# A change to a kernel

A Trainium2 kernel in raw Bass. Each change is traced through the code before it is run; then its result is given, and at the end why.

## The inputs

From the reference program:

~~~python
kernel_name = 'mk_seq_postln_d2_jaxref_r8_a7a0d8'
~~~

The reference program's inputs, by name, type and shape:

~~~text
L0_attn_x: float32 [4, 512, 128]
L0_attn_w_qkv: float32 [128, 3072]
L0_attn_b_qkv: float32 [3072]
L0_attn_w_out: float32 [1024, 128]
L0_attn_b_out: float32 [128]
L0_ffn_norm_g: float32 [128]
L0_ffn_norm_b: float32 [128]
L0_ffn_slot_g: float32 [128]
L0_ffn_slot_b: float32 [128]
L0_ffn_scale: float32 [1]
L0_ffn_slot_embeds: float32 [16, 64, 128]
L0_ffn_Wg: float32 [16, 128, 256]
L0_ffn_bg: float32 [16, 256]
L0_ffn_Wu: float32 [16, 128, 256]
L0_ffn_bu: float32 [16, 256]
L0_ffn_Wd: float32 [16, 256, 128]
L0_ffn_bd: float32 [16, 128]
L1_attn_Wq: float32 [128, 128]
L1_attn_bq: float32 [128]
L1_attn_Wkv_down: float32 [128, 32]
L1_attn_bkv_down: float32 [32]
L1_attn_Wkv_up: float32 [32, 256]
L1_attn_bkv_up: float32 [256]
L1_attn_Wo: float32 [128, 128]
L1_attn_bo: float32 [128]
L1_ffn_gate_w: float32 [128, 8]
L1_ffn_w_gate: float32 [8, 128, 352]
L1_ffn_w_up: float32 [8, 128, 352]
L1_ffn_w_down: float32 [8, 352, 128]
~~~

## The kernel

This version passes the check below. Parts that the changes do not touch are left out, as marked.

~~~python
import numpy as np
from contextlib import ExitStack
import concourse.bass as bass
from concourse import mybir
F32 = mybir.dt.float32
F32R = mybir.dt.float32r
I32 = mybir.dt.int32
U32 = mybir.dt.uint32
ALU = mybir.AluOpType
ACT = mybir.ActivationFunctionType
AX = mybir.AxisListType
P = 128
B, T, D = 4, 512, 128
NB = T // P
NT = B * NB
H0, HD0 = 16, 64
E0, S0, F0 = 16, 64, 256
ST = E0 * S0 // P
H1, HD1, LAT = 16, 8, 32
G1 = 4
HG = H1 // G1
# ... lines 22 to 25 left out
def wait(eng, sem, value):
    if not isinstance(value, int) or value > 0:
        eng.wait_ge(sem, value)
# ... lines 29 to 31 left out
    def wait(self, eng, n):
        if n > 0:
            eng.wait_ge(self.sem, self.base + n)
    def done(self, n):
        self.base += n
class Phase:
# ... lines 38 to 41 left out
    def ps(self, name, shape, dt=F32):
        return self.stack.enter_context(self.nc.psum_tensor(f"{self.tag}_{name}", shape, dt))
# ... lines 44 to 49 left out
def pipeline(eng, stages, per, iters):
    for u in range(per):
        for stage, lag in stages:
            if u >= lag:
                stage(0, u - lag)
    with eng.Fori(1, iters) as i:
        for u in range(per):
            for stage, lag in stages:
                stage(i if u >= lag else i - 1, (u - lag) % per)
    for u in range(max(lag for _, lag in stages)):
        for stage, lag in stages:
            if u < lag:
                stage(iters - 1, per + u - lag)
def transpose_tokens(nc, tag, sems, src, dst, ident, tiles=NT):
    s_t, s_c = sems["turned"], sems["turn_copied"]
    with Phase(nc, tag) as ph:
        pt = [ph.ps(f"pt{k}", [P, T]) for k in range(2)]
        with nc.Block() as block:
# ... lines 68 to 75 left out
            def _(v):
                for b in range(tiles // NB):
                    s_t.wait(v, b + 1)
                    nc.vector.tensor_copy(dst[:, b * T:(b + 1) * T], pt[b % 2][:, :]).then_inc(s_c.sem, 1)
    s_t.done(tiles // NB)
    s_c.done(tiles // NB)
class Norm:
    def __init__(self, nc, ph, sems, src, dst, tiles, epsc, gain=None, shift=None, scale=None):
        self.nc, self.sems, self.src, self.dst, self.tiles, self.epsc = nc, sems, src, dst, tiles, epsc
# ... lines 85 to 87 left out
    def vector(self, v):
        nc, sems, src, dst, tiles, stats, mv = self.nc, self.sems, self.src, self.dst, self.tiles, self.stats, self.mv
        for t in range(tiles):
            nc.vector.bn_stats(stats[:, t, :], src[:, t, :]).then_inc(sems["stats"].sem, 1)
# ... lines 92 to 97 left out
        for t in range(tiles):
            nc.vector.tensor_scalar(dst[:, t, :], src[:, t, :], mv[:, t, 0:1], self.rstd[:, t:t + 1],
                                    ALU.subtract, ALU.mult).then_inc(sems["normed"].sem, 1)
        if self.gain is not None:
            sems["normed"].wait(v, tiles)
            wide = [P, tiles, D]
            nc.vector.tensor_tensor(dst[:, :, :], dst[:, :, :], self.gain.unsqueeze(1).broadcast_to(wide),
                                    ALU.mult).then_inc(sems["gained"].sem, 1)
            sems["gained"].wait(v, 1)
            nc.vector.tensor_tensor(dst[:, :, :], dst[:, :, :], self.shift.unsqueeze(1).broadcast_to(wide),
                                    ALU.add).then_inc(sems["shifted"].sem, 1)
            if self.scale is not None:
                sems["shifted"].wait(v, 1)
                nc.vector.tensor_scalar(dst[:, :, :], dst[:, :, :], self.scale[:, 0:1], None, ALU.mult).then_inc(sems["scaled"].sem, 1)
    def scalar(self, a):
        self.sems["mean_var"].wait(a, self.tiles)
        self.nc.scalar.activation(self.std[:, :], self.mv[:, :, 1], ACT.Sqrt,
                                  bias=self.epsc[:, 0:1]).then_inc(self.sems["std"].sem, 1)
# ... lines 116 to 120 left out
def norm_rows(nc, tag, sems, src, dst, tiles, epsc, gain=None, shift=None, out=None):
    s_x, s_out = sems["normed"], sems["out"]
    with Phase(nc, tag) as ph:
        norm = Norm(nc, ph, sems, src, dst, tiles, epsc, gain, shift)
        with nc.Block() as block:
# ... lines 126 to 131 left out
            if out is not None:
                @block.sync
                def _(sp):
                    for b in range(B):
                        s_x.wait(sp, NB * (b + 1))
                        sp.dma_start(out[b].rearrange("(n p) d -> p n d", p=P),
                                     dst[:, b * NB:(b + 1) * NB, :]).then_inc(s_out.sem, 16)
                    s_out.wait(sp, 16 * B)
    norm.done()
def preamble(nc, a, sems, x_nat, xT, ident, mask, ones, epsc, jobs, rows, sc, se, seT, w, posT, posb, wo, bo, QKV, small,
             s_w, s_wo, s_own, s_1):
    with Phase(nc, "pre") as ph:
        rows_in = [ph.sb(f"rows{k}", [P, P]) for k in range(len(jobs))]
        XT = [ph.ps(f"xt{k}", [P, T]) for k in range(NB)]
        CT = [ph.ps(f"ct{k}", [P, P]) for k in range(2)]
        s_id, s_x, s_rows, s_f, s_t, s_c, s_ct, s_cc, s_set, s_b8, s_z, s_pb, s_st, s_sc, s_pos = (ph.sem(n) for n in (
            "ident_in", "x_in", "rows_in_", "slots_in", "turned", "copied", "columns_", "columns_out", "set", "scaled",
            "zeros", "posb_", "slots_turned", "slots_out", "positions"))
        norm = Norm(nc, ph, sems, se, se, ST, epsc, rows[:, 2, :], rows[:, 3, :], sc)
        def key_rows(e, half):
            part = slice(half * HD0, (half + 1) * HD0)
            for k in range(2):
                h = H0 + 8 * k + 4 * half
                e.tensor_tensor(posb[part, k, :, :], posT[part, None, :].broadcast_to([HD0, 4, T]),
                                jobs[0][3][part, h:h + 4].unsqueeze(2).broadcast_to([HD0, 4, T]), ALU.add).then_inc(s_pb, 1)
        with nc.Block() as block:
            @block.sync
            def _(sp):
                sp.dma_start(ident[:, :], a["ident"]).then_inc(s_id, 16)
# ... lines 161 to 164 left out
                sp.dma_start(bo[:, :], a["L0_attn_b_out"][None, :].broadcast_to([P, D])).then_inc(s_pos, 16)
                w_c = a["L0_attn_w_qkv"].rearrange("p (h c d) -> p c h d", h=H0, c=3)
# ... lines 167 to 173 left out
                for t in range(2):
                    for par in range(2):
                        sp.dma_start(QKV[t][HD0:HD0 + GT, par, :, :].rearrange("p t h -> p (t h)"), a["own"][t]).then_inc(s_own, 16)
            @block.scalar
            def _(act):
                for k, (parts, r, n, dst) in enumerate(jobs):
                    for r0, c0, src in parts:
                        act.dma_start(rows_in[k][r0:r0 + src.shape[0], c0:c0 + src.shape[1]], src).then_inc(s_rows, 16)
                act.dma_start(se[:, :, :], a["L0_ffn_slot_embeds"].rearrange("(t q) s d -> (q s) t d", q=2)).then_inc(s_f, 16)
                act.dma_start(sc[:, :], a["L0_ffn_scale"][None, :].broadcast_to([P, 1])).then_inc(s_f, 16)
                for k, n in enumerate(("norm_g", "norm_b", "slot_g", "slot_b")):
                    act.dma_start(rows[:, k, :], a["L0_ffn_" + n][None, :].broadcast_to([P, D])).then_inc(s_f, 16)
                norm.scalar(act)
                act.dma_start(mask[:, :], a["mask"]).then_inc(s_1, 16)
                for dst, src in small:
                    act.dma_start(dst, src).then_inc(s_1, 16)
            @block.gpsimd
            def _(g):
                for t in QKV:
                    nc.gpsimd.memset(t[HD0:P, :, :, :], 0.0).then_inc(s_z, 1)
                g.wait_ge(s_pos, 32)
                g.wait_ge(s_cc, 1)
                key_rows(nc.gpsimd, 1)
            @block.tensor
            def _(pe):
                pe.wait_ge(s_id, 16)
                pe.wait_ge(s_x, 16 * B)
                for b in range(B):
                    for n in range(NB):
                        last = nc.tensor.transpose(XT[b][:, n * P:(n + 1) * P], x_nat[:, b * NB + n, :], ident[:, :])
                    last.then_inc(s_t, 1)
                pe.wait_ge(s_rows, 16 * sum(len(j[0]) for j in jobs))
                for k, (parts, r, n, dst) in enumerate(jobs):
                    wait(pe, s_cc, k - 1)
                    nc.tensor.transpose(CT[k % 2][0:n, 0:r], rows_in[k][0:r, 0:n], ident[0:r, 0:r]).then_inc(s_ct, 1)
                sems["scaled"].wait(pe, 1)
                for b in range(ST // NB):
                    for n in range(NB):
                        last = nc.tensor.transpose(XT[b][:, n * P:(n + 1) * P], se[:, b * NB + n, :], ident[:, :])
                    last.then_inc(s_st, 1)
            @block.vector
            def _(v):
                nc.vector.memset(ones[:, :], 1.0 / T).then_inc(s_set, 1)
                nc.vector.memset(epsc[:, :], EPS).then_inc(s_set, 1)
                for b in range(B):
                    v.wait_ge(s_t, b + 1)
                    nc.vector.tensor_copy(xT[:, b * T:(b + 1) * T], XT[b][:, :]).then_inc(s_c, 1)
                for k, (parts, r, n, dst) in enumerate(jobs):
                    v.wait_ge(s_ct, k + 1)
                    nc.vector.tensor_copy(dst[0:n, 0:r], CT[k % 2][0:n, 0:r]).then_inc(s_cc, 1)
                bias = jobs[0][3]
                v.wait_ge(s_cc, 1)
                nc.vector.tensor_scalar(bias[:, 0:H0], bias[:, 0:H0], HD0 ** -0.5, None, ALU.mult).then_inc(s_b8, 1)
                v.wait_ge(s_pos, 32)
                key_rows(nc.vector, 0)
                nc.vector.tensor_tensor(x_nat[:, :, :], x_nat[:, :, :], bo[:, None, :].broadcast_to([P, NT, D]), ALU.add)
                v.wait_ge(s_f, 96)
                norm.vector(v)
                for b in range(ST // NB):
                    v.wait_ge(s_st, b + 1)
                    nc.vector.tensor_copy(seT[:, b * T:(b + 1) * T], XT[b][:, :]).then_inc(s_sc, 1)
    norm.done()
GT = P // H0
GC = P // GT
NOT_OWN = -2.0 ** 100
def attention0(nc, x_nat, xT, ident, w, bias, wo, posb, QKV, s_w, s_wo, s_own):
    SL = 4 * NB
    L_S, L_R, L_T, L_PV, L_O, L_Y = 4, 5, 6, 7, 8, 9
    with Phase(nc, "a0") as ph:
        V = ph.sb("vrows", [P, 8, 4, HD0])
        PR = ph.sb("probs", [P, 4, 4, P])
        PT = ph.sb("probsT", [P, 2, 4, P])
        OT = ph.sb("oT", [P, 2, P, H0 // 2])
        nmax, sums, rsum = (ph.sb(n, [P, 4, 4]) for n in ("nmax", "sums", "rsum"))
        PJ = [ph.ps(f"proj{k}", [P, 4, P]) for k in range(2)]
        SC = [ph.ps(f"scores{k}", [P, 4, P]) for k in range(2)]
        TB, VB, OB, Y = (ph.ps(n, [P, 4, P]) for n in ("turned", "vturned", "outT", "y"))
        s_pj, s_pe, s_S, s_mx, s_e, s_r, s_n = (ph.sem(n) for n in ("projected", "proj_in", "scored", "maxed", "exped", "recip", "normed"))
        s_vt, s_vc, s_T, s_tc, s_pv, s_oa, s_od, s_y, s_x = (
            ph.sem(n) for n in ("vturned_", "v_in", "turned_", "copied", "pv", "o_a", "o_d", "y_", "x"))
        def project(i, u):
            q, s = u // 4, u % 4
            if s == 3:
                return
            for k in range(2):
                m = 6 * q + 2 * s + k
                wait(nc.tensor, s_pe, 2 * (i * 24 + m - 1))
                for j in range(4):
                    last = nc.tensor.matmul(PJ[k][:, j, :], w[:, s, 4 * k + j, :, :].rearrange("p h d -> p (h d)"),
                                            xT[:, bass.ds(i * T + q * P, P)], start=True, stop=True)
                last.then_inc(s_pj, 1)
        def group(t, u, n):
            q, s = u // 4, u % 4
            at = (4 * s + n) * GT
            return t[:, q % 2, at:at + GT, :].rearrange("p t h -> p (t h)")
        def turn_v(i, u):
            q, s = u // 4, u % 4
            if s == 0:
                wait(nc.tensor, s_pe, 2 * (i * 24 + 6 * q + 6))
            wait(nc.tensor, s_vc, i * SL + u)
            for n in range(4):
                last = nc.tensor.transpose(VB[:, n, :], group(QKV[2], u, n), ident[:, :])
            last.then_inc(s_vt, 1)
        def scores(i, u):
            wait(nc.tensor, s_e, i * SL + u - 1)
            for n in range(4):
                last = nc.tensor.matmul(SC[u % 2][:, n, :], group(QKV[0], u, n), group(QKV[1], u, n), start=True, stop=True)
            last.then_inc(s_S, 1)
        def turn(i, u):
            wait(nc.tensor, s_n, i * SL + u + 1)
            wait(nc.tensor, s_tc, i * SL + u)
            for n in range(4):
                last = nc.tensor.transpose(TB[:, n, :], PR[:, u % 4, n, :], ident[:, :])
            last.then_inc(s_T, 1)
        def pv(i, u):
            wait(nc.tensor, s_tc, i * SL + u + 1)
            wait(nc.tensor, s_vc, i * SL + u + 1)
            wait(nc.tensor, s_oa, i * SL + u)
            wait(nc.tensor, s_od, i * SL + u)
            for n in range(4):
                last = nc.tensor.matmul(OB[0:HD0, n, :], V[:, u % 8, n, :], PT[:, u % 2, n, :], start=True, stop=True)
            last.then_inc(s_pv, 1)
        def out_proj(i, u):
            q, s = u // 4, u % 4
            if s < 3:
                return
            wait(nc.tensor, s_oa, i * SL + u + 1)
            wait(nc.tensor, s_od, i * SL + u + 1)
            wait(nc.tensor, s_x, i * NB + q)
            for m in range(H0 // 2):
                last = nc.tensor.matmul(Y[:, 0, :], OT[:, q % 2, :, m], wo[:, m, :], start=(m == 0), stop=(m == H0 // 2 - 1))
            last.then_inc(s_y, 1)
        def proj_in(i, u):
            q, s = u // 4, u % 4
            if s == 3:
                return
            n = i * SL + 4 * q - 4
            wait(nc.vector, s_vt if s == 2 else s_S, n)
            for k in range(2):
                wait(nc.vector, s_pj, i * 24 + 6 * q + 2 * s + k + 1)
                for half in range(2):
                    rows = slice(half * HD0, (half + 1) * HD0)
                    h = 8 * k + 4 * half
                    out = QKV[s][0:HD0, q % 2, :, h:h + 4].rearrange("p t h -> p h t")
                    if s == 1:
                        last = nc.vector.tensor_tensor(out, PJ[k][rows, :, :], posb[rows, k, :, q * P:(q + 1) * P], ALU.add)
                    else:
                        last = nc.vector.scalar_tensor_tensor(
                            out=out, in0=PJ[k][rows, :, :], scalar=HD0 ** -0.5 if s == 0 else 1.0,
                            in1=bias[rows, s * H0 + h:s * H0 + h + 4].unsqueeze(2).broadcast_to([HD0, 4, P]),
                            op0=ALU.mult, op1=ALU.add)
                    last.then_inc(s_pe, 1)
        def neg_max(i, u):
            wait(nc.vector, s_S, i * SL + u + 1)
            wait(nc.vector, s_e, i * SL + u - 3)
            nc.vector.tensor_reduce(nmax[:, u % 4, :], SC[u % 2][:, :, :], AX.X, ALU.max, negate=True).then_inc(s_mx, 1)
        def recip(i, u):
            wait(nc.vector, s_e, i * SL + u + 1)
            wait(nc.vector, s_n, i * SL + u - 3)
            nc.vector.reciprocal(rsum[:, u % 4, :], sums[:, u % 4, :]).then_inc(s_r, 1)
        def o_rows(u, par):
            q, s = u // 4, u % 4
            dst = OT[par * HD0:(par + 1) * HD0, q % 2, 4 * s * GT:(4 * s + 4) * GT, :]
            src = OB[0:HD0, :, :].rearrange("p n (t m r) -> p (n t) m r", t=GT, r=2)[:, :, :, par]
            return dst, src
        def o_free(eng, i, u):
            q, s = u // 4, u % 4
            if s == 0:
                wait(eng, s_y, i * NB + q - 1)
        def o_out_v(i, u):
            wait(nc.vector, s_pv, i * SL + u + 1)
            wait(nc.vector, s_oa, i * SL + u + 1)
            dst, src = o_rows(u, 1)
            o_free(nc.vector, i, u)
            nc.vector.tensor_copy(dst, src).then_inc(s_od, 1)
        def add(i, u):
            q, s = u // 4, u % 4
            if s < 3:
                return
            wait(nc.vector, s_y, i * NB + q + 1)
            x = x_nat[:, bass.ds(i * NB + q, 1), :].rearrange("p o d -> p (o d)")
            nc.vector.tensor_tensor(x, Y[:, 0, :], x, ALU.add).then_inc(s_x, 1)
        def exps(i, u):
            wait(nc.scalar, s_mx, i * SL + u + 1)
            wait(nc.scalar, s_r, i * SL + u - 3)
            wait(nc.scalar, s_T, i * SL + u - 3)
            for n in range(4):
                last = nc.scalar.activation(PR[:, u % 4, n, :], SC[u % 2][:, n, :], ACT.Exp,
                                            bias=nmax[:, u % 4, n:n + 1], accum_out=sums[:, u % 4, n:n + 1])
            last.then_inc(s_e, 1)
        def v_in(i, u):
            wait(nc.scalar, s_vt, i * SL + u + 1)
            wait(nc.scalar, s_pv, i * SL + u - 7)
            nc.scalar.activation(V[:, u % 8, :, :], VB[:, :, 0:HD0], ACT.Copy).then_inc(s_vc, 1)
        def copy_turned(i, u):
            wait(nc.scalar, s_T, i * SL + u + 1)
            wait(nc.scalar, s_pv, i * SL + u - 1)
            nc.scalar.activation(PT[:, u % 2, :, :], TB[:, :, :], ACT.Copy).then_inc(s_tc, 1)
        def o_out_a(i, u):
            wait(nc.scalar, s_pv, i * SL + u + 1)
            dst, src = o_rows(u, 0)
            o_free(nc.scalar, i, u)
            nc.scalar.activation(dst, src, ACT.Copy).then_inc(s_oa, 1)
        def normalise(i, u):
            wait(nc.gpsimd, s_r, i * SL + u + 1)
            pr = PR[:, u % 4, :, :]
            nc.gpsimd.tensor_tensor(pr, pr, rsum[:, u % 4, :].unsqueeze(2).broadcast_to([P, 4, P]), ALU.mult).then_inc(s_n, 1)
        with nc.Block() as block:
            @block.tensor
            def _(pe):
                pe.wait_ge(s_w, 16 * 12)
                pe.wait_ge(s_own, 16 * 4)
                pe.wait_ge(s_wo, 16)
                pipeline(pe, [(turn_v, L_S), (scores, L_S), (turn, L_T), (project, 0), (pv, L_PV), (out_proj, L_Y)], SL, B)
            @block.vector
            def _(v):
                pipeline(v, [(o_out_v, L_O), (neg_max, L_S), (recip, L_R), (proj_in, 0), (add, L_Y)], SL, B)
            @block.scalar
            def _(a):
                pipeline(a, [(o_out_a, L_O), (v_in, L_S), (exps, L_S), (copy_turned, L_T)], SL, B)
            @block.gpsimd
            def _(g):
# ... lines 396 to 401 stand in the diff
        DT = ph.sb("dispatchT", [P, 2, NB, P])
        nmax, sums, rsum = (ph.sb(n, [P, 2, 1]) for n in ("nmax", "sums", "rsum"))
        LG = [ph.ps(f"logits{k}", [P, T]) for k in range(2)]
        TB = [ph.ps(f"turned{k}", [P, NB, P]) for k in range(2)]
# ... lines 406 to 473 stand in the diff
    with Phase(nc, "e0") as ph:
        wg, wu = ph.sb("wg", [P, R, F0]), ph.sb("wu", [P, R, F0])
        wd = ph.sb("wd", [P, R, KF, D])
        bdb = ph.sb("bd", [P, ST, D])
        h, hu = ph.sb("h", [P, 2, KF, C]), ph.sb("hu", [P, 2, KF, C])
        G = [ph.ps(f"gate{k}", [P, KF, C]) for k in range(2)]
        U = [ph.ps(f"up{k}", [P, KF, C]) for k in range(2)]
        EO = [ph.ps(f"out{k}", [P, B, D]) for k in range(2)]
        s_w = [ph.sem(f"weights{q}") for q in range(R)]
        s_bd, s_g, s_h, s_m, s_d, s_o = (ph.sem(n) for n in ("bd_in", "gated", "gelu", "times", "down", "out_"))
        def load(sp, i, q):
            e = i * R + q
            sp.dma_start(wg[:, q, :], Wg[bass.ds(e, 1)].rearrange("o d f -> d (o f)")).then_inc(s_w[q], 16)
            sp.dma_start(wu[:, q, :], Wu[bass.ds(e, 1)].rearrange("o d f -> d (o f)")).then_inc(s_w[q], 16)
            sp.dma_start(wd[:, q, :, :], Wd[bass.ds(e, 1)].rearrange("o (k p) n -> p (o k) n", p=P)).then_inc(s_w[q], 16)
        def gate_up(i, u):
            n = i * R + u
            wait(nc.tensor, s_w[u], (i + 1) * 48)
            wait(nc.tensor, s_m, n - 1)
            for bank, ww in ((G, wg), (U, wu)):
                for k in range(KF):
                    last = nc.tensor.matmul(bank[u % 2][:, k, :].rearrange("p (b s) -> p b s", b=B),
                                            ww[:, u, k * P:(k + 1) * P],
                                            slotsT[:, :, bass.ds(n * S0, S0)], start=True, stop=True)
            last.then_inc(s_g, 1)
        def down(i, u):
            n = i * R + u
            wait(nc.tensor, s_m, n + 1)
            wait(nc.tensor, s_o, i * (R // 2) + u // 2 - 1)
# ... lines 503 to 508 left out
        def gelu(i, u):
            n = i * R + u
            wait(nc.scalar, s_g, n + 1)
            wait(nc.scalar, s_m, n - 1)
            for k in range(KF):
                last = nc.scalar.activation(h[:, u % 2, k, :], G[u % 2][:, k, :], ACT.Gelu,
                                            bias=bgT[:, bass.ds(n * KF + k, 1)])
            last.then_inc(s_h, 1)
        def times(i, u):
# ... lines 518 to 524 left out
            last.then_inc(s_m, 1)
        def out(i, u):
            if u % 2 == 1:
# ... lines 528 to 530 left out
                nc.vector.tensor_tensor(eout[:, bass.ds(st, 1), :, :].rearrange("p o b d -> p (o b) d"), EO[u // 2][:, :, :],
                                        bdb[:, bass.ds(st, 1), :].broadcast_to([P, B, D]),
                                        ALU.add).then_inc(s_o, 1)
        with nc.Block() as block:
            @block.sync
            def _(sp):
                for q in range(2):
                    src = bd.rearrange("(t q) d -> q t d", q=2)[q:q + 1]
                    sp.dma_start(bdb[q * S0:(q + 1) * S0, :, :], src.broadcast_to([S0, ST, D])).then_inc(s_bd, 16)
# ... lines 540 to 555 left out
def combine0(nc, x_nat, xnT, seT, eout, ident):
    L_T, L_Y = 1, 2
    with Phase(nc, "c0") as ph:
        xs = ph.sb("xs", [P, T])
# ... lines 560 to 563 left out
        LG = [ph.ps(f"logits{k}", [P, ST * P]) for k in range(2)]
        TB = ph.ps("turned", [P, ST, P])
        Y = [ph.ps(f"y{k}", [P, T]) for k in range(2)]
        s_xs, s_l, s_mx, s_e, s_r, s_T, s_ta, s_td, s_y, s_o = (
            ph.sem(n) for n in ("xs_in", "logits_", "maxed", "exped", "recip", "turned_", "copied_a", "copied_d", "mixed", "out"))
        HS = ST // 2
        def logits(b, u):
            if u == 0:
                wait(nc.tensor, s_xs, b + 1)
            wait(nc.tensor, s_e, b * NB + u - 1)
            for k in range(2):
                last = nc.tensor.matmul(LG[u % 2][:, k * T:(k + 1) * T], xs[:, u * P:(u + 1) * P],
                                        seT[:, k * T:(k + 1) * T], start=True, stop=True)
            last.then_inc(s_l, 1)
        def turn(b, u):
            wait(nc.tensor, s_e, b * NB + u + 1)
            wait(nc.tensor, s_ta, b * NB + u)
            wait(nc.tensor, s_td, b * NB + u)
            for k in range(ST):
                last = nc.tensor.transpose(TB[:, k, :], CO[:, u % 2, k * P:(k + 1) * P], ident[:, :])
            last.then_inc(s_T, 1)
        def mix(b, u):
            wait(nc.tensor, s_ta, b * NB + u + 1)
            wait(nc.tensor, s_td, b * NB + u + 1)
            wait(nc.tensor, s_o, b * NB + u - 1)
            for k in range(ST):
                last = nc.tensor.matmul(Y[u % 2][:, 0:D], CT[:, u % 2, k, :],
                                        eout[:, k, bass.ds(b, 1), :].rearrange("p o d -> p (o d)"),
                                        start=(k == 0), stop=(k == ST - 1))
            last.then_inc(s_y, 1)
        def neg_max(b, u):
            wait(nc.vector, s_l, b * NB + u + 1)
            wait(nc.vector, s_e, b * NB + u - 1)
            nc.vector.tensor_reduce(nmax[:, u % 2, :], LG[u % 2][:, :], AX.X, ALU.max, negate=True).then_inc(s_mx, 1)
        def recip(b, u):
            wait(nc.vector, s_e, b * NB + u + 1)
            wait(nc.vector, s_o, b * NB + u - 3)
            nc.vector.reciprocal(rsum[:, u % 4, :], sums[:, u % 4, :]).then_inc(s_r, 1)
# ... lines 602 to 605 left out
        def add(b, u):
# ... lines 607 to 611 left out
        def exps(b, u):
            wait(nc.scalar, s_mx, b * NB + u + 1)
            wait(nc.scalar, s_r, b * NB + u - 3)
            wait(nc.scalar, s_T, b * NB + u - 1)
            nc.scalar.activation(CO[:, u % 2, :], LG[u % 2][:, :], ACT.Exp, bias=nmax[:, u % 2, :],
                                 accum_out=sums[:, u % 4, :]).then_inc(s_e, 1)
# ... lines 618 to 638 left out
def prepare1(nc, xT, ident, qsT, ksT, vN, inf, bias, ones, wq, wd, wu, bu, cos, sin, s_w):
    W4, HALF = [P, NB, H1, HD1], HD1 // 2
    PER = 2
    TURNS = 2 * G1
    with Phase(nc, "p1") as ph:
# ... lines 644 to 656 left out
        PT = [ph.ps(f"turned{k}", [P, T]) for k in range(2)]
        s_pq, s_qT, s_pc, s_cT, s_pn, s_kv = (ph.sem(n) for n in ("pq_", "qT_", "pc_", "cT_", "pn_", "pkv_"))
        s_x = {s: ph.sem("x_" + s) for s in "qk"}
        s_t = {s: ph.sem("products_" + s) for s in "qk"}
# ... lines 661 to 715 left out
        def turns(i, u):
            b = i * PER + u
            for k in range(TURNS):
# ... lines 719 to 723 left out
                for n in range(NB):
                    r = n * H1 + k % G1 * HG
                    src = st["qk"[k // G1]][u][:, r:r + HG, :, :].rearrange("p h r d -> p (h r d)")
# ... lines 727 to 747 left out
        def turned_out(i, u):
            b = i * PER + u
            for k in range(TURNS):
                wait(nc.scalar, s_tt, b * TURNS + k + 1)
                dst = (qsT, ksT)[k // G1][:, k % G1, bass.ds(b * T, T)]
# ... lines 753 to 818 left out
def attention1(nc, x_nat, xT, qsT, ksT, vN, inf, mask, ident, bias, Wo, bo_in, s_c):
    SL = 4 * G1
    TL = 4 * SL
    L_S, L_T, L_PV = 2, 6, 7
    with Phase(nc, "a1") as ph:
# ... lines 824 to 826 left out
        PT = ph.sb("probsT", [P, 2, HG, T])
# ... lines 828 to 834 left out
        TB = [ph.ps(f"turned{k}", [P, 2, T]) for k in range(2)]
        OB = ph.ps("outT", [P, T])
        s_wo, s_z = ph.sem("wout"), ph.sem("zeros")
        s_qz, s_vz, s_S, s_b, s_e = (ph.sem(n) for n in ("q_in", "v_in", "scored", "biased", "exped"))
        s_T, s_ta, s_td, s_pv, s_o = (ph.sem(n) for n in ("turned_", "copied_a", "copied_d", "pv", "o_out"))
        s_fv, s_fg = ph.sem("first_v_"), ph.sem("first_g_")
        s_s, s_rc, s_dv, s_m, s_n, s_nc, s_y, s_x, s_xb = (ph.sem(n) for n in (
# ... lines 842 to 849 left out
        def head_v(b, u):
            g, j = u // 4, u % 4
            if j == 0:
                wait(nc.gpsimd, s_pv, b * SL + u - 4)
                src = vN[:, bass.ds(b * NB, NB), g * HG * HD1:(g + 1) * HG * HD1].rearrange("p n (h d) -> p n h d", h=HG)
# ... lines 855 to 868 left out
        def turn(b, u, half):
            g, j = u // 4, u % 4
            wait(nc.tensor, (s_td, s_ta)[half], b * SL + u)
            for h in range(2):
                for r in range(NB):
                    last = nc.tensor.transpose(TB[half][:, h, r * P:(r + 1) * P],
                                               PR[:, g % 2, 2 * half + h, r, j * P:(j + 1) * P], ident[:, :])
            last.then_inc(s_T, 1)
# ... lines 877 to 916 left out
        def exps(b, u, tiles):
            g, j = u // 4, u % 4
            for r in tiles:
                wait(nc.scalar, s_b, b * TL + 4 * u + r + 1)
                pr = PR[:, g % 2, j, r, :]
                last = nc.scalar.activation(pr, pr, ACT.Exp, bias=least[:, j, r:r + 1], scale=-1.0)
            return last
# ... lines 924 to 1010 left out
def gates1(nc, xT, combine, gw, num, s_w):
    W = [P, NT, E1]
    with Phase(nc, "g1") as ph:
        lg, ex, pr, top = (ph.sb(n, W) for n in ("lg", "ex", "pr", "top"))
        c1, c2 = ph.sb("c1", W), ph.sb("c2", W)
        at, atf = ph.sb("at", W, U32), ph.sb("atf", W)
        mx, sm, rs, s2, r2 = (ph.sb(n, [P, NT]) for n in ("mx", "sm", "rs", "s2", "r2"))
        wt = ph.sb("wt", [P, 2, NT])
        LG = ph.ps("logits", [P, NT, E1])
        s_l, s_c, s_e, s_m = (ph.sem(n) for n in ("l", "chain", "exped", "tops"))
# ... lines 1021 to 1062 left out
def experts1(nc, x_nat, xT, combine, w_gate, w_up, w_down):
    PER = 2 * B
    L_G, L_D = 2, 3
    with Phase(nc, "e1") as ph:
# ... lines 1067 to 1074 left out
        Y = [ph.ps(f"out{k}", [P, NB, D]) for k in range(2)]
# ... lines 1076 to 1078 left out
        s_g, s_h, s_m, s_d, s_y = (ph.sem(n) for n in ("gated", "silu", "times", "down", "added"))
# ... lines 1080 to 1104 left out
        def down(i, u):
            q = u // B
            wait(nc.tensor, s_m, (i * PER + u + 1) * FT)
            wait(nc.tensor, s_y, i * PER + u - 1)
# ... lines 1109 to 1127 left out
        def keep_high(i, u):
            q, b = u // B, u % B
            if b == 0:
                wait(nc.scalar, s_wh, i * 2 + q + 1)
                nc.scalar.activation(wH[:, q, :, :], w32[:, q, :, :], ACT.Copy).then_inc(s_wc, 1)
        def silu(i, u):
            for k in range(FT):
                m = u * FT + k
                wait(nc.scalar, s_g, i * PER * FT + m + 1)
                wait(nc.scalar, s_m, i * PER * FT + m - 1)
                nc.scalar.activation(h[0:size[k], m % 2, :], G[m % 2][0:size[k], :], ACT.Silu).then_inc(s_h, 1)
        def times(i, u):
            wait(nc.vector, s_d, i * PER + u - 1)
            for k in range(FT):
                m = u * FT + k
                wait(nc.vector, s_h, i * PER * FT + m + 1)
                nc.vector.tensor_tensor(hu[0:size[k], u % 2, k, :], U[m % 2][0:size[k], :], h[0:size[k], m % 2, :],
                                        ALU.mult).then_inc(s_m, 1)
        def add(i, u):
            q, b = u // B, u % B
            wait(nc.vector, s_d, i * PER + u + 1)
            wait(nc.vector, s_y, i * PER + u - B + 1)
# ... lines 1150 to 1155 left out
        with nc.Block() as block:
            @block.sync
            def _(sp):
                for q in range(2):
                    load(sp, 0, q)
                with sp.Fori(1, E1 // 2) as i:
                    for q in range(2):
                        sp.wait_ge(s_d, i * PER + (q - 1) * B)
# ... lines 1164 to 1168 left out
            def _(a):
                for b in range(B):
                    at = slice(b * T, (b + 1) * T)
                    a.wait_ge(s_xh, b + 1)
                    nc.scalar.activation(xH[:, at], x32[:, at], ACT.Copy).then_inc(s_xc, 1)
                pipeline(a, [(keep_high, 0), (silu, L_G)], PER, E1 // 2)
            @block.vector
            def _(v):
                for b in range(B):
                    at = slice(b * T, (b + 1) * T)
                    high(x32[:, at], xT[:, at]).then_inc(s_xh, 1)
                for b in range(B):
                    at = slice(b * T, (b + 1) * T)
                    v.wait_ge(s_xh, b + 1)
                    nc.vector.tensor_tensor(xL[:, at], xT[:, at], x32[:, at], ALU.subtract).then_inc(s_xl, 1)
                pipeline(v, [(split_high, 0), (times, L_G), (add, L_D)], PER, E1 // 2)
            @block.gpsimd
            def _(g):
                pipeline(g, [(split_rest, 0)], PER, E1 // 2)
def build(nc, a, out, stop=99):
    with ExitStack() as top:
# ... lines 1190 to 1192 left out
        ident, ones = sb("ident", [P, P]), sb("ones", [P, P])
        epsc, mask = sb("epsc", [P, 1]), sb("mask", [P, HG])
        bqkv = sb("bqkv", [P, 3 * H0])
# ... lines 1196 to 1198 left out
        sems = {n: Counted(top.enter_context(nc.semaphore(n))) for n in (
            "turned", "turn_copied", "stats", "mean_var", "std", "rstd", "normed", "gained", "shifted", "scaled", "out")}
# ... lines 1201 to 1203 left out
        s_w, s_wo, s_own, s_1 = (top.enter_context(nc.semaphore(n)) for n in ("w_qkv_in", "w_out_in", "own_in", "small_1"))
        early = top.enter_context(ExitStack())
        def sb1(name, shape):
            return early.enter_context(nc.sbuf_tensor(name, shape, F32))
        rows, sc, se, seT = sb1("rows", [P, 4, D]), sb1("sc", [P, 1]), sb1("se", [P, ST, D]), sb1("seT", [P, ST * P])
        with ExitStack() as first:
            def sb0(name, shape):
                return first.enter_context(nc.sbuf_tensor(name, shape, F32))
            w = sb0("w_qkv", [P, 3, H0 // 2, 2, HD0])
            posT, wo, bo = sb0("posT", [P, T]), sb0("wo0", [P, H0 // 2, D]), sb0("bo0", [P, D])
            posb = sb0("posb", [P, 2, 4, T])
            QKV = [sb0(n, [P, 2, P, H0]) for n in ("q_cols", "k_cols", "v_cols")]
            b_qkv = a["L0_attn_b_qkv"].rearrange("(h c d) -> c h d", c=3, d=HD0)
            preamble(nc, a, sems, x_nat, xT, ident, mask, ones, epsc, [
                ([(c * H0, half * HD0, b_qkv[c]) for c in range(3) for half in range(2)], 3 * H0, P, bqkv),
                ([(0, 0, a["L0_ffn_bg"].rearrange("e (k p) -> (e k) p", p=P))], E0 * F0 // P, P, bgT),
                ([(0, 0, a["L0_ffn_bu"].rearrange("e (k p) -> (e k) p", p=P))], E0 * F0 // P, P, buT),
                ([(0, 0, a["L1_attn_bq"][None, :])], 1, P, b1[:, 0:1]),
                ([(0, 0, a["L1_attn_bkv_down"][None, :])], 1, LAT, b1[:, 1:2]),
            ], rows, sc, se, seT, w, posT, posb, wo, bo, QKV, (
                (wq[:, :], a["L1_attn_Wq"]), (wd[:, :], a["L1_attn_Wkv_down"]), (wu[:, :], a["L1_attn_Wkv_up"]),
                (bu[:, :], a["L1_attn_bkv_up"][None, :].broadcast_to([P, 2 * D])),
                (cos[:, :, :], a["cos"]), (sin[:, :, :], a["sin"]),
                (gw[:, :], a["L1_ffn_gate_w"]), (num[:, :], a["numbers"])), s_w, s_wo, s_own, s_1)
            if stop >= 1:
                attention0(nc, x_nat, xT, ident, w, bqkv, wo, posb, QKV, s_w, s_wo, s_own)
                norm_rows(nc, "n0", sems, x_nat, x_nat, NT, epsc)
        if stop >= 2:
            with ExitStack() as mid:
                def sb2(name, shape, dt=F32):
                    return mid.enter_context(nc.sbuf_tensor(name, shape, dt))
                xn, xnT = sb2("xn", [P, NT, D]), sb2("xnT", [P, B * T])
                slotsT, eout = sb2("slotsT", [P, B, ST * P]), sb2("eout", [P, ST, B, D])
                norm_rows(nc, "n1", sems, x_nat, xn, NT, epsc, rows[:, 0, :], rows[:, 1, :])
                transpose_tokens(nc, "t1", sems, xn, xnT, ident)
                dispatch0(nc, xn, xnT, seT, slotsT, ident)
                experts0(nc, ident, slotsT, eout, bgT, buT, a["L0_ffn_Wg"], a["L0_ffn_Wu"], a["L0_ffn_Wd"], a["L0_ffn_bd"])
                combine0(nc, x_nat, xnT, seT, eout, ident)
            early.close()
            norm_rows(nc, "n3", sems, x_nat, x_nat, NT, epsc)
        if stop >= 3:
            transpose_tokens(nc, "t3", sems, x_nat, xT, ident)
            with ExitStack() as mid:
# ... lines 1247 to 1250 left out
                bias = sb3("bias", [P, NB, T])
                s_bias = mid.enter_context(nc.semaphore("att_bias_in"))
                with nc.Block() as block:
                    @block.sync
                    def _(sp):
                        sp.dma_start(bias[:, :, :], a["att_bias"]).then_inc(s_bias, 16)
                prepare1(nc, xT, ident, qsT, ksT, vN, inf, b1, ones, wq, wd, wu, bu, cos, sin, s_1)
                attention1(nc, x_nat, xT, qsT, ksT, vN, inf, mask, ident, bias, a["L1_attn_Wo"], a["L1_attn_bo"], s_bias)
            norm_rows(nc, "n4", sems, x_nat, x_nat, NT, epsc)
        if stop >= 4:
            transpose_tokens(nc, "t4", sems, x_nat, xT, ident)
# ... lines 1262 to 1265 left out
def _constants():
# ... lines 1267 to 1279 left out
    bias = (f(-0.1) * np.log(np.abs(dist) + f(1.0)) + np.log(decay + f(1e-9))).astype(f)
# ... lines 1281 to 1303 left out
~~~

## The check

Each version is built for the chip and then run in the instruction-level simulator with its race detector on. The run must end, and the outputs must be finite and agree with the reference within bounds. A version can fail by a data race, a semaphore race, a deadlock, NaN or inf, wrong values, a read of memory that it has not written, or a refusal by the build. The simulator fills memory that was never written with NaN and refuses most reads of bytes that still belong to an earlier tile.

## Change 1, to the kernel above

~~~diff
--- before.py
+++ after.py
@@ -396,6 +396,7 @@
                 pipeline(g, [(normalise, L_R)], SL, B)
 def dispatch0(nc, xn, xnT, seT, slotsT, ident):
     L_T, L_M = 2, 3
+    PER = 2 * ST
     with Phase(nc, "d0") as ph:
         xs = ph.sb("xs", [P, 2, NB, D])
         DI = ph.sb("dispatch", [P, 2, T])
@@ -406,68 +407,68 @@
         SB_ = [ph.ps(f"slots{k}", [P, T]) for k in range(2)]
         s_xs, s_l, s_mx, s_e, s_r, s_n, s_T, s_t, s_m, s_o = (
             ph.sem(n) for n in ("xs_in", "logits_", "maxed", "exped", "recip", "normed", "turned_", "copied", "mixed", "out"))
-        def logits(b, u):
-            wait(nc.tensor, s_e, b * ST + u - 1)
-            nc.tensor.matmul(LG[u % 2][:, :], seT[:, u * P:(u + 1) * P], xnT[:, bass.ds(b * T, T)],
+        def logits(i, u):
+            wait(nc.tensor, s_e, i * PER + u - 1)
+            nc.tensor.matmul(LG[u % 2][:, :], seT[:, u % ST * P:(u % ST + 1) * P], xnT[:, bass.ds((i * 2 + u // ST) * T, T)],
                              start=True, stop=True).then_inc(s_l, 1)
-        def turn(b, u):
-            wait(nc.tensor, s_n, b * ST + u + 1)
-            wait(nc.tensor, s_t, b * ST + u - 1)
+        def turn(i, u):
+            wait(nc.tensor, s_n, i * PER + u + 1)
+            wait(nc.tensor, s_t, i * PER + u - 1)
             for n in range(NB):
                 last = nc.tensor.transpose(TB[u % 2][:, n, :], DI[:, u % 2, n * P:(n + 1) * P], ident[:, :])
             last.then_inc(s_T, 1)
-        def mix(b, u):
-            wait(nc.tensor, s_t, b * ST + u + 1)
-            if u == 0:
-                wait(nc.tensor, s_xs, b + 1)
-            wait(nc.tensor, s_o, b * ST + u - 1)
+        def mix(i, u):
+            wait(nc.tensor, s_t, i * PER + u + 1)
+            if u % ST == 0:
+                wait(nc.tensor, s_xs, i * 2 + u // ST + 1)
+            wait(nc.tensor, s_o, i * PER + u - 1)
             for n in range(NB):
-                last = nc.tensor.matmul(SB_[u % 2][:, 0:P], xs[:, 0, n, :], DT[:, u % 2, n, :],
+                last = nc.tensor.matmul(SB_[u % 2][:, 0:P], xs[:, u // ST, n, :], DT[:, u % 2, n, :],
                                         start=(n == 0), stop=(n == NB - 1))
             last.then_inc(s_m, 1)
-        def neg_max(b, u):
-            wait(nc.vector, s_l, b * ST + u + 1)
-            wait(nc.vector, s_e, b * ST + u - 1)
+        def neg_max(i, u):
+            wait(nc.vector, s_l, i * PER + u + 1)
+            wait(nc.vector, s_e, i * PER + u - 1)
             nc.vector.tensor_reduce(nmax[:, u % 2, :], LG[u % 2][:, :], AX.X, ALU.max, negate=True).then_inc(s_mx, 1)
-        def recip(b, u):
-            wait(nc.vector, s_e, b * ST + u + 1)
-            wait(nc.vector, s_n, b * ST + u - 1)
+        def recip(i, u):
+            wait(nc.vector, s_e, i * PER + u + 1)
+            wait(nc.vector, s_n, i * PER + u - 1)
             nc.vector.reciprocal(rsum[:, u % 2, :], sums[:, u % 2, :]).then_inc(s_r, 1)
-        def copy_turned(b, u):
-            wait(nc.vector, s_T, b * ST + u + 1)
-            wait(nc.vector, s_m, b * ST + u - 1)
+        def copy_turned(i, u):
+            wait(nc.vector, s_T, i * PER + u + 1)
+            wait(nc.vector, s_m, i * PER + u - 1)
             nc.vector.tensor_copy(DT[:, u % 2, :, :], TB[u % 2][:, :, :]).then_inc(s_t, 1)
-        def exps(b, u):
-            wait(nc.scalar, s_mx, b * ST + u + 1)
-            wait(nc.scalar, s_r, b * ST + u - 1)
-            wait(nc.scalar, s_T, b * ST + u - 1)
+        def exps(i, u):
+            wait(nc.scalar, s_mx, i * PER + u + 1)
+            wait(nc.scalar, s_r, i * PER + u - 1)
+            wait(nc.scalar, s_T, i * PER + u - 1)
             nc.scalar.activation(DI[:, u % 2, :], LG[u % 2][:, :], ACT.Exp, bias=nmax[:, u % 2, :],
                                  accum_out=sums[:, u % 2, :]).then_inc(s_e, 1)
-        def slots_out(b, u):
-            wait(nc.scalar, s_m, b * ST + u + 1)
-            nc.scalar.activation(slotsT[:, bass.ds(b, 1), u * P:(u + 1) * P].rearrange("p o s -> p (o s)"),
+        def slots_out(i, u):
+            wait(nc.scalar, s_m, i * PER + u + 1)
+            nc.scalar.activation(slotsT[:, bass.ds(i * 2 + u // ST, 1), u % ST * P:(u % ST + 1) * P].rearrange("p o s -> p (o s)"),
                                  SB_[u % 2][:, 0:P], ACT.Copy).then_inc(s_o, 1)
-        def stage_x(b, u):
-            if u == 0:
-                wait(nc.gpsimd, s_m, b * ST)
-                nc.gpsimd.tensor_copy(xs[:, 0, :, :], xn[:, bass.ds(b * NB, NB), :]).then_inc(s_xs, 1)
-        def normalise(b, u):
-            wait(nc.gpsimd, s_r, b * ST + u + 1)
+        def stage_x(i, u):
+            if u % ST == 0:
+                wait(nc.gpsimd, s_m, i * PER + u - ST)
+                nc.gpsimd.tensor_copy(xs[:, u // ST, :, :], xn[:, bass.ds((i * 2 + u // ST) * NB, NB), :]).then_inc(s_xs, 1)
+        def normalise(i, u):
+            wait(nc.gpsimd, s_r, i * PER + u + 1)
             nc.gpsimd.tensor_tensor(DI[:, u % 2, :], DI[:, u % 2, :], rsum[:, u % 2, :].broadcast_to([P, T]),
                                     ALU.mult).then_inc(s_n, 1)
         with nc.Block() as block:
             @block.tensor
             def _(pe):
-                pipeline(pe, [(logits, 0), (turn, L_T), (mix, L_M)], ST, B)
+                pipeline(pe, [(logits, 0), (turn, L_T), (mix, L_M)], PER, B // 2)
             @block.vector
             def _(v):
-                pipeline(v, [(neg_max, 0), (recip, 1), (copy_turned, L_T)], ST, B)
+                pipeline(v, [(neg_max, 0), (recip, 1), (copy_turned, L_T)], PER, B // 2)
             @block.scalar
             def _(a):
-                pipeline(a, [(exps, 0), (slots_out, L_M)], ST, B)
+                pipeline(a, [(exps, 0), (slots_out, L_M)], PER, B // 2)
             @block.gpsimd
             def _(g):
-                pipeline(g, [(normalise, 1), (stage_x, L_M)], ST, B)
+                pipeline(g, [(normalise, 1), (stage_x, L_M + 1)], PER, B // 2)
 def experts0(nc, ident, slotsT, eout, bgT, buT, Wg, Wu, Wd, bd):
     R, C = 4, B * S0
     KF = F0 // P
~~~

### Trace

Step 1. Hunks in order.
- `PER = 2 * ST` is new in `dispatch0`. ST = E0*S0//P = 16*64//128 = 8, so PER = 16.
- `logits`, `turn`, `mix`: thresholds go from `b * ST + u` to `i * PER + u`. Token and slot columns use `i * 2 + u // ST` and `u % ST`. `mix` reads `xs[:, u // ST, ...]` and waits on `s_xs` when `u % ST == 0`.
- `neg_max`, `recip`, `copy_turned`, `exps`: renumbered thresholds only.
- `slots_out`: the slotsT index uses `i * 2 + u // ST` and `u % ST`.
- `stage_x`: writes both halves of `xs`, waits `s_m` at `i * PER + u - ST`, increments `s_xs`.
- `normalise`: renumbered threshold.
- Block: all four pipelines run with per = PER and iters B // 2 = 2. On gpsimd the lag of `stage_x` goes from `L_M` = 3 to `L_M + 1` = 4.

Step 2. Index arithmetic. With i = 0, u runs 0..15: batch u // 8 = 0, 1. With i = 1: batches 2, 3. `(i*2+u//ST)*T` gives columns 0, 512, 1024, 1536, each 512 wide, ending at 2048 = B*T. `u % ST * P` parses as (u % 8)*128, up to 896, within 1024. `(i*2+u//ST)*NB` gives rows 0, 4, 8, 12 of 16. All are in bounds, and every batch and slot tile is covered once.

Step 3. Double buffer of `xs`. The tile is `[P, 2, NB, D]`, so index `u // ST` in {0, 1} is legal and its size does not change. Slot 0 is rewritten by `stage_x(1, 0)`, which waits for s_m >= 16 + 0 - 8 = 8, so the mixes for u = 0..7 of i = 0 have completed. Those are all the readers of slot 0. Slot 1 is rewritten by `stage_x(1, 8)`, waiting for s_m >= 16, which covers mixes 8..15. At i = 0 the thresholds are -8 and 0, and the helper skips both, since neither slot has an earlier reader. The overwrite is closed by `wait(nc.gpsimd, s_m, i * PER + u - ST)`.

Step 4. Read side of `xs`. `mix(0,0)` waits for s_xs >= 1, `mix(0,8)` for 2, `mix(1,0)` for 3, `mix(1,8)` for 4. `stage_x` makes exactly four increments in that order. The counts match, so no read precedes its write. What is left to test is whether each increment can be reached.

Step 5. Question: does lag 4 on gpsimd still let `stage_x(0,0)` run before something that depends on `mix(0,0)`? The prologue of `pipeline` emits, per u, the stages in list order when `u >= lag`. The streams near the start are as follows.
- Tensor u=3: logits(3), turn(1), mix(0). Tensor u=4: logits(4), turn(2), mix(1).
- Vector u=3: neg_max(3), recip(2), copy_turned(1). Vector u=4: neg_max(4), recip(3), copy_turned(2).
- Scalar u=3: exps(3), slots_out(0). Scalar u=4: exps(4), slots_out(1).
- Gpsimd u=3: normalise(2). Gpsimd u=4: normalise(3), stage_x(0).

Step 6. First trips by hand. logits(0), (1): s_l = 2, with logits(1) waiting on s_e at 0, which is skipped. neg_max(0) and exps(0) give s_e = 1. neg_max(1), recip(0) give s_r = 1. normalise(0) at gpsimd u=1 gives s_n = 1. Tensor u=2: logits(2) needs s_e >= 1, turn(0) needs s_n >= 1; then s_T = 1. Vector u=2: neg_max(2) needs s_l 3 and s_e 1, recip(1) needs s_e 2, copy_turned(0) needs s_T 1, giving s_t = 1. exps(2) needs s_mx 3, s_r 1, s_T 1, giving s_e = 3. normalise(1) gives s_n = 2. All of these proceed.

Step 7. Round u=3. logits(3) needs s_e >= 2; s_l becomes 4. turn(1) needs s_n >= 2 and `s_t` at 0; s_T becomes 2. Tensor then reaches mix(0): `wait(nc.tensor, s_t, ... + 1)` is met with s_t = 1, then `wait(nc.tensor, s_xs, i * 2 + u // ST + 1)` requires s_xs >= 1. At this point s_xs = 0. Vector: neg_max(3) passes with s_l 4 and s_e 2; recip(2) passes with s_e 3 and gives s_r = 3; copy_turned(1) gives s_t = 2. exps(3) passes with s_mx 4, s_r 2, s_T 2, giving s_e = 4. slots_out(0) waits on s_m >= 1, which needs mix(0). normalise(2) passes with s_r 3.

Step 8. Round u=4 on gpsimd. normalise(3) comes first and waits for s_r >= 4. The fourth increment of s_r is recip(3), in vector round u=4. Ahead of it in that stream stands neg_max(4), with `wait(nc.vector, s_l, i * PER + u + 1)`, so s_l >= 5. The fifth increment of s_l is logits(4), in tensor round u=4, behind mix(0). mix(0) is stopped at s_xs >= 1, and s_xs is incremented only by stage_x(0), behind normalise(3).

Step 9. Possible escape: could an engine pass its blocked wait? The Trainium skill's architecture overview gives each engine its own instruction stream with its own program counter. The tensor engine page allows only LDWEIGHTS to be pulled ahead of in-flight MATMULs, while MATMULs stay in program order. logits(4) is a matmul with its own completion increment, so s_l cannot reach 5. No other statement in `dispatch0` increments s_xs, s_l or s_r. The cycle stands: mix(0) → stage_x(0) → normalise(3) → recip(3), behind neg_max(4) → logits(4) → mix(0).

Step 10. Comparison with lag 3. There gpsimd round u=3 is normalise(2), stage_x(0). normalise(2) needs recip(2), behind neg_max(3), which needs logits(3), ahead of mix(0). That arrangement terminates, so the extra round is what creates the cycle; renumbering and slots do not.

Step 11. Remaining places. Parities `u % 2` carry over because 16 is even. Epilogue stages for lag 4 run u = 12..15 of i = 1, which covers stage_x without losing its work at u = 8. Before the stall, TB, LG and DI reuse keeps its former guards on `s_t`, `s_e`, `s_r`, `s_T`. Nothing in rounds 0 to 3 looks unordered.

Step 12. Weighing. Indices, counts and both `xs` slots hold. The cycle in steps 7 to 9 depends on no timing and arises in the first four rounds of the prologue. The forecast is a run that stops with tensor waiting on s_xs, gpsimd on s_r, vector on s_l and scalar on s_m.

Verdict before the run: it deadlocks (chance of passing: 2 in 100).

### Result

The version deadlocked.

~~~text
DeadlockException: Deadlock detected!
simulate(): machine quiescent with 38 timeline(s) still parked — deadlock:
  core 0 I-3078: parked on SemWait { wait: SyncWait { sync_type: semaphore, id: 146, ant_name: Some("d0_xs_in"), wait_mode: sem_ge_imm, wait_value: Some(1), wait_reg: None }, receive_overhead_ns: 29 }
  core 0 I-3537: parked on SemWait { wait: SyncWait { sync_type: semaphore, id: 147, ant_name: Some("d0_logits_"), wait_mode: sem_ge_imm, wait_value: Some(5), wait_reg: None }, receive_overhead_ns: 11 }
  core 0 I-3819: parked on SemWait { wait: SyncWait { sync_type: semaphore, id: 154, ant_name: Some("d0_mixed"), wait_mode: sem_ge_imm, wait_value: Some(1), wait_reg: None }, receive_overhead_ns: 8 }
  core 0 I-4010: parked on SemWait { wait: SyncWait { sync_type: semaphore, id: 150, ant_name: Some("d0_recip"), wait_mode: sem_ge_imm, wait_value: Some(4), wait_reg: None }, receive_overhead_ns: 35 }
[cut]
~~~

## Trying a fix

Step 8 found this cycle. The printed lines match it: `d0_xs_in` at 1 is `mix(0, 0)`, `d0_recip` at 4 is `normalise(0, 3)`, `d0_logits_` at 5 is `neg_max(0, 4)`, and `d0_mixed` at 1 is `slots_out(0, 0)`. The rest of the message is cut.

~~~diff
--- before.py
+++ after.py
@@ -469,5 +469,5 @@
             @block.gpsimd
             def _(g):
-                pipeline(g, [(normalise, 1), (stage_x, L_M + 1)], PER, B // 2)
+                pipeline(g, [(normalise, 1), (stage_x, L_M)], PER, B // 2)
 def experts0(nc, ident, slotsT, eout, bgT, buT, Wg, Wu, Wd, bd):
     R, C = 4, B * S0
~~~

With lag `L_M`, `stage_x(0, 0)` follows `normalise(0, 2)`, which needs only `logits(0, 3)`, issued before `mix(0, 0)`. The other three stagings likewise precede their mixes. Both halves of `xs` stay in use: the rewrites wait for `s_m` at 8 and 16, after all readers of their half. No space or count changes. The remaining risk is a fault in the new numbering that the deadlock hid, but the checked indices, parities and thresholds hold. Chance of passing: 95 in 100.

The patched version passed the check.

The run confirms that lag `L_M` ends the deadlock with the renumbering and both halves of `xs` kept; the patched version was not run on a chip. The patch cures the fault. It gives up the round of delay that the change gave `stage_x`, and adds no wait. The other three pipelines keep their lags, and no other printed line of `dispatch0` needs mending.

## Why change 1 failed

The rule comes from the code: a stream does not pass its own unmet wait, so a producer must not stand behind a wait that can be met only by work that its consumer's stream issues after the consumer. Before the change, lag `L_M` gave `stage_x` the same round as its `mix`, behind nothing that needed later tensor work. The Trainium skill's TensorE page lets only LDWEIGHTS be pulled ahead, with MATMULs in program order, so a chip would hang too (not run).

The trace in hindsight. Steps 7 and 8 decided it, and the four waits they follow are the ones the message prints. One phrase is false, in step 12: the cycle "arises in the first four rounds of the prologue". Only tensor and scalar park in round u=3, the fourth; `normalise(0, 3)` and `neg_max(0, 4)` park in round u=4, the fifth, as steps 7 and 8 themselves set out. The recounted thresholds for `xs` reuse, 8 and 16, hold, and so do the four `s_xs` increments. The patched version keeps `PER, B // 2`, the renumbering and both halves of `xs`, and passes, which bears out step 10 in laying the stall on the extra round alone.

To carry over. When a stage's lag changes in a software pipeline over several in-order engines, write out each engine's issue order for the rounds around each producer and its consumer, and check that the producer does not sit behind a wait that, directly or through the issue order of other engines, can be met only by work issued after its own consumer.
